# A change to a kernel

A Trainium2 kernel in raw Bass. Each change is traced through the code before it is run; then its result is given, and at the end why.

## The inputs

The reference program's inputs, by name, type and shape:

~~~text
L0_attn_hidden_states: float32 [8, 256, 256]
L0_attn_wq: float32 [256, 2048]
L0_attn_wk: float32 [256, 512]
L0_attn_wv: float32 [256, 512]
L0_attn_wo: float32 [2048, 256]
L0_attn_query_scale: float32 [128]
L0_attn_key_scale: float32 [128]
L0_ffn_Wg: float32 [8, 256, 256]
L0_ffn_Wu: float32 [8, 256, 256]
L0_ffn_Wd: float32 [8, 256, 256]
L0_ffn_Ga: float32 [2, 256, 64]
L0_ffn_Gb: float32 [2, 64, 256]
L0_ffn_Ua: float32 [2, 256, 64]
L0_ffn_Ub: float32 [2, 64, 256]
L0_ffn_Da: float32 [2, 256, 64]
L0_ffn_Db: float32 [2, 64, 256]
L0_ffn_Wr: float32 [256, 8]
L0_ffn_temperature: float32 [1]
L0_c: float32 [8, 256]
L0_wmod: float32 [256, 1536]
~~~

## The kernel

This version passes the check below. Parts that the changes do not touch are left out, as marked.

~~~python
from contextlib import ExitStack
import numpy as np
import concourse.bass as bass
from concourse import mybir
F32 = mybir.dt.float32
F32R = mybir.dt.float32r
ALU = mybir.AluOpType
ACT = mybir.ActivationFunctionType
AX_X = mybir.AxisListType.X
P = 128
B, S, E = 8, 256, 256
H, KV, D = 16, 4, 128
# ... lines 13 to 15 left out
NE, F, R, NL = 8, 256, 64, 2
TT = S // P
KT = E // P
NT = B * TT
SLOTS = H // 2
QKV = (2 * KV + H) * D
CHUNK = 512
CHUNKS = QKV // CHUNK
CENTER = 1.0 / np.e
LOWER, UPPER = 0.5 - float(np.log(4.0 / 3.0)), 0.5
SCALE = 1.0 / float(np.sqrt(D)) / CAP
ORDER = (NL, NL + 1, *range(NL), *range(NL + 2, NE))
# ... lines 28 to 31 left out
NP = len(PROJ)
ROT = [u for u in PROJ if u[0] != "v"]
NR = len(ROT)
NQ = NR - TT
RING = 4
# ... lines 37 to 45 left out
LATE = NT // 4 - 1
TILES = [(e, n) for e in range(2) for n in range(LATE)] + [(0, LATE), (1, LATE)] + [(e, n) for e in range(2, NE) for n in range(NT // 4)]
FIRST_OF = {e: min(m for m, tile in enumerate(TILES) if tile[0] == e) for e in range(NE)}
LAST_OF = {e: max(m for m, tile in enumerate(TILES) if tile[0] == e) for e in range(NE)}
SLOT_UP = {59: [0], 60: [1], 61: [2], 62: [3], 63: [4], 64: [5, 6], 65: [7]}
SLOT_DOWN = {61: [0], 62: [1], 63: [2], 64: [3], 65: [4, 5]}
NEXT = 4
# ... lines 53 to 64 stand in the diff
    return ROT.index(PROJ[p])
def live(s):
    return 0 <= s < ALL
def units_of(s):
    b, i = divmod(s, SLOTS)
    first = [(0, p) for p in FIRST_PROJ.get(s, ())]
    return first + [(b + later, p) for later, p in SLOT_PROJ[i] if 0 < b + later < B]
def turns_of(s):
    b, i = divmod(s, SLOTS)
    first = [(0, r) for r in FIRST_TURN.get(s, ())]
# ... lines 75 to 105 left out
def down_before(d):
    m, half = divmod(d, 2)
    return max((2 * w + half for w in range(m) if TILES[w][1] == TILES[m][1]), default=None)
def build(nc, a, out):
    ctx = ExitStack()
    at = [-(-nc.sbuf_base // 32) * 32]
    def place(name, shape, dt, offset):
        return nc.alloc_sbuf_tensor_at(name, shape, dt, offset=offset)
    def sb(name, shape, dt=F32):
        offset = at[0]
        at[0] += -(-4 * int(np.prod(shape[1:])) // 32) * 32
        return place(name, shape, dt, offset)
    def ps(name, shape):
        return ctx.enter_context(nc.psum_tensor(name, shape, F32))
    def sem(name):
        return ctx.enter_context(nc.semaphore(name))
    with ctx:
        x_all = sb("x_all", [P, NT, E])
# ... lines 124 to 126 left out
        mv2 = sb("mv2", [P, NT, 2])
        veps2 = sb("veps2", [P, NT])
        rstd2 = sb("rstd2", [P, NT])
        wr = sb("wr", [P, KT, NE])
# ... lines 131 to 137 stand in the diff
        stats = sb("stats", [P, TT, 6])
        mv = sb("mv", [P, TT, 2])
        veps = sb("veps", [P, TT])
# ... lines 141 to 149 left out
        wo_at = at[0]
        wo_hi = sb("wo_hi", [P, H, E], F32R)
# ... lines 152 to 164 left out
        probs_at = at[0]
# ... lines 166 to 169 left out
        y_at = at[0]
# ... lines 171 to 173 left out
        w_at = at[0]
# ... lines 175 to 178 left out
        rows_at = at[0]
        rows = sb("rows", [P, RING, 4, D])
        sq_at = at[0]
# ... lines 182 to 187 left out
        raw_at = at[0]
        raw_e = sb("raw_e", [P, 2, 6, F])
        h2f_at = at[0]
        h2f = [sb(f"h2f{b}", [P, KT, S]) for b in range(4)]
        BLOCK, HALF = 4 * KT * CHUNK, 4 * 6 * F
        raw_p = place("raw_p", [P, CHUNKS, KT, CHUNK], F32, wo_at)
        spare = place("spare", [P, 4, 2 * E], F32, h2f_at)
        h2f += [place(f"h2f{b}", [P, KT, S], F32, raw_at + HALF + (b - 4) * BLOCK // 2) for b in (4, 5)]
        h2f += [place("h2f6", [P, KT, S], F32, w_at + 4 * BLOCK + HALF), place("h2f7", [P, KT, S], F32, probs_at)]
        h2_hi = [place(f"h2_hi{n}", [P, KT, 2 * S], F32R, w_at + n * BLOCK) for n in range(4)]
        h2_lo = [place(f"h2_lo{n}", [P, KT, 2 * S], F32R, w_at + (CHUNKS + n) * BLOCK) for n in range(4)]
        we_hi = [place("we_hi0", [P, 6, F], F32R, k_at[0]), place("we_hi1", [P, 6, F], F32R, w_at + 4 * BLOCK)]
        we_lo = [place("we_lo0", [P, 6, F], F32R, k_at[0] + HALF), place("we_lo1", [P, 6, F], F32R, w_at + (CHUNKS + 4) * BLOCK)]
        silu = place("silu", [P, 2, 2 * S], F32, prod_at)
        mid = place("mid", [P, 2, 2 * S], F32, prod_at + 4 * 4 * S)
# ... lines 203 to 214 stand in the diff
        raw_o = raw_e[:].rearrange("p a m f -> p (a m f)").rearrange("p (r k n) -> p r k n", r=RAW_RING, k=KT)
        def raw_w(c):
            kind, n = LOADS[c]
            return raw_p[:, n] if kind == "w" else raw_o[:, n % RAW_RING]
        wmod_sb = x_all[:, TT:TT + 6 * KT, :].rearrange("p (k j) e -> p k (j e)", k=KT)
        grow, gabs, gsgn, gfin = (spare[0:B, n, :] for n in range(4))
        gates_dram = nc.dram_tensor("gate_rows_dram", (B, 2 * E), F32, kind="Internal").ap()
# ... lines 222 to 226 left out
        ps_g = [ps_proj[:, 0, :], ps_s[:, 0, :]]
        ps_u = [ps_proj[:, 1, :], ps_s[:, 1, :]]
        ps_d = [ps_turn[:, 1, :], ps_o[:]]
# ... lines 230 to 239 left out
        out_done = sem("out_done")
# ... lines 241 to 247 left out
        gates_b_in = sem("gates_b_in")
# ... lines 249 to 269 left out
        rope_turned = sem("rope_turned")
# ... lines 271 to 296 left out
        h2_split = sem("h2_split")
        small_in = sem("small_in")
        logits_ready = sem("logits_ready")
        logits_read = sem("logits_read")
        router_act = sem("router_act")
        router = sem("router")
        low_ready = sem("low_ready")
        we_added = sem("we_added")
        we_hi_done = sem("we_hi_done")
        we_split = sem("we_split")
        gu_ready = sem("gu_ready")
        silu_done = sem("silu_done")
        smooth_done = sem("smooth_done")
        mid_done = sem("mid_done")
        mid_hi_done = sem("mid_hi_done")
# ... lines 312 to 318 stand in the diff
        def _(sp):
            sp.dma_start(wmod_sb[:, :, 0:2 * E], a["wmod"][:, :, 0:2 * E]).then_inc(wmod_in[0], 16)
            for c in range(2):
                sp.dma_start(raw_w(c), a["wqkv"][:, LOADS[c][1]]).then_inc(raw_in[c], 16)
            sp.dma_start(ident[:], a["ident"]).then_inc(ident_in, 16)
            sp.dma_start(cs[:], a["cs"]).then_inc(cs_in, 16)
            for c in range(2, CHUNKS):
                sp.dma_start(raw_w(c), a["wqkv"][:, LOADS[c][1]]).then_inc(raw_in[c], 16)
                if c == 3:
                    sp.dma_start(wmod_sb[:, :, 2 * E:], a["wmod"][:, :, 2 * E:]).then_inc(wmod_in[1], 16)
            for c in range(CHUNKS, CHUNKS + RAW_RING):
                sp.dma_start(raw_w(c), a["wo"][:, LOADS[c][1]]).then_inc(raw_in[c], 16)
            sp.wait_ge(mod_rows, 1)
            sp.dma_start(x_all[:, TT:NT, :], a["x"][:, TT:NT, :]).then_inc(x_in[1], 16)
            sp.dma_start(wr[:], a["wr"]).then_inc(small_in, 16)
            sp.dma_start(tri[:], a["tri"]).then_inc(small_in, 16)
            sp.dma_start(temp[:], a["temp"]).then_inc(small_in, 16)
            sp.wait_ge(w_lo_done, CHUNKS + 1)
            sp.dma_start(raw_w(CHUNKS + RAW_RING), a["wo"][:, RAW_RING]).then_inc(raw_in[CHUNKS + RAW_RING], 16)
            sp.wait_ge(gate_rows, 5)
            sp.dma_start(gates_dram, gfin).then_inc(gates_out, 16)
            sp.wait_ge(gates_out, 16)
            def gate(b):
                sp.dma_start(gates_a[:, b % 2, :], gates_dram[b, 0:E].unsqueeze(0).broadcast_to([P, E])).then_inc(gates_in[b % 2], 16)
            def expert(e):
                sp.dma_start(raw_e[:, e % 2], a["we"][:, e]).then_inc(expert_in[e % 2], 16)
            gate(0)
            gate(1)
            sp.wait_ge(w_lo_done, len(LOADS))
            expert(0)
            for b in range(2, B):
# ... lines 350 to 355 stand in the diff
            sp.wait_ge(y_ready, B)
            sp.dma_start(lowA[:], a["lowA"]).then_inc(low_in, 16)
            sp.dma_start(lowB[:], a["lowB"]).then_inc(low_in, 16)
            sp.dma_start(gates_b[:], gates_dram[:, E:2 * E].unsqueeze(0).broadcast_to([P, B, E])).then_inc(gates_b_in, 16)
# ... lines 360 to 369 stand in the diff
                pe.matmul(dst, hi, w_h, start=first, stop=False, skip_group_check=True)
                pe.matmul(dst, hi, w_l, start=False, stop=False, skip_group_check=True)
                return pe.matmul(dst, lo, w_h, start=False, stop=last, skip_group_check=True)
            def modulation_columns(dst, blocks):
                for j, block_of in enumerate(blocks):
                    for et in range(KT):
                        for k in range(KT):
                            at = block_of * E + et * P
                            mm = pe.matmul(dst[:, (2 * j + et) * B:(2 * j + et + 1) * B], wmod_sb[:, k, at:at + P],
                                           scT[:, k, :], start=(j == 0 and et == 0 and k == 0), stop=(k == KT - 1),
                                           skip_group_check=True)
                mm.then_inc(mod_cols, 1)
            def bank_free(n, bank):
# ... lines 383 to 390 left out
                elif kind == "l":
                    pe.wait_ge(logits_read, of[0] + 1)
# ... lines 393 to 398 left out
            def turn_h(b):
# ... lines 400 to 404 left out
                for k in range(KT):
                    for t in range(TT):
                        mm = pe.transpose(ps_turn[:, bank, k * S + t * P:k * S + (t + 1) * P], xn[:, t, k * P:(k + 1) * P], ident[:])
                mm.then_inc(h_turned, 1)
            def turn_rows(b, r):
# ... lines 410 to 412 left out
                for i in range(4):
                    mm = pe.transpose(ps_turn[:, bank, i * P:(i + 1) * P], rows[:, (NR * b + r) % RING, i, :], ident[:])
                mm.then_inc(rope_turned, 1)
            def turn_o(s):
# ... lines 417 to 419 left out
                for t in range(TT):
                    for h in range(2):
                        mm = pe.transpose(ps_turn[:, bank, (2 * t + h) * P:(2 * t + h + 1) * P], o_rows[:, t, h, :], ident[:])
                mm.then_inc(o_turned, 1)
            def project(b, p):
# ... lines 425 to 436 left out
                for k in range(KT):
                    mm = three(ps_proj[:, u % 2, :], h_hi[:, k, t * P:(t + 1) * P], h_lo[:, k, t * P:(t + 1) * P],
                               w_hi[:, c, k, :], w_lo[:, c, k, :], k == 0, k == KT - 1)
                mm.then_inc(proj_ready, 1)
            def scores(s):
# ... lines 442 to 447 left out
                for t in range(TT):
                    q = slice(2 * pair, 2 * pair + 2)
                    mm = three(ps_s[:, t, :], kT_hi[b % 2][:, t, g, :], kT_lo[b % 2][:, t, g, :],
# ... lines 451 to 453 left out
            def weighted(s, t):
# ... lines 455 to 462 left out
                for h in range(2):
                    for k in range(TT):
                        at = (2 * k + h) * S + t * P
                        mm = pe.matmul(ps_o[:, h * (D + 1):(h + 1) * (D + 1)], probs[:, s % 2, at:at + P],
# ... lines 467 to 469 left out
            def out_proj(s):
# ... lines 471 to 476 left out
                for t in range(TT):
                    for h in range(2):
                        mm = three(ps_y[:, t * E:(t + 1) * E], oT_hi[:, t, h, :], oT_lo[:, t, h, :],
# ... lines 480 to 483 left out
            def turn_h2(b):
# ... lines 485 to 487 left out
                for k in range(KT):
                    for t in range(TT):
                        mm = pe.transpose(ps_turn[:, bank, k * S + t * P:k * S + (t + 1) * P], xn[:, t, k * P:(k + 1) * P], ident[:])
                mm.then_inc(h2_turned, 1)
            def router_logits(b):
# ... lines 493 to 496 left out
                for t in range(TT):
                    for k in range(KT):
                        mm = pe.matmul(ps_turn[:, bank, t * NE:(t + 1) * NE], h2f[b][:, k, t * P:(t + 1) * P], wr[:, k, :],
                                       start=(t == 0 and k == 0), stop=(k == KT - 1), skip_group_check=True)
                mm.then_inc(logits_ready, 1)
            def up(g):
# ... lines 503 to 506 left out
                if e == 0:
                    pe.wait_ge(h2_split, 1 + max(BATCH_OF_H2.index(b) for b in (2 * n, 2 * n + 1)))
                pair = up_pair(g)
                if (was := last_with(up_pair, g)) is not None:
                    pe.wait_ge(mid_done, was + 1)
                elif pair == 0:
                    pe.wait_ge(rotated, NR * B)
                else:
                    pe.wait_ge(exp_done, ALL)
                for dst, w0 in ((ps_g[pair], 0), (ps_u[pair], 2)):
                    for k in range(KT):
                        mm = three(dst, we_hi[e % 2][:, w0 + k, f * P:(f + 1) * P], we_lo[e % 2][:, w0 + k, f * P:(f + 1) * P],
                                   h2_hi[n][:, k, :], h2_lo[n][:, k, :], k == 0, k == KT - 1)
                    mm.then_inc(gu_ready, 1)
            def down(d):
                m, half = divmod(d, 2)
                e, n = TILES[m]
                bank = down_bank(d)
                pe.wait_ge(we_split, 3 * e + 3)
                pe.wait_ge(mid_split, 2 * m + 2)
                if (was := last_with(down_bank, d)) is not None:
                    pe.wait_ge(acc_done, 2 * was + 2)
                elif bank == 0:
                    bank_free(len(TURN_LIST), 1)
                else:
# ... lines 532 to 540 stand in the diff
                if i == 0:
                    pe.wait_ge(low_in, 32)
                    pe.wait_ge(y_gated, B)
                elif i == 1:
# ... lines 545 to 547 left out
                for k in range(KT):
                    mm = pe.matmul((ps_y[:], ps_turn[:, 0, :])[i % 2][:, k * F:(k + 1) * F], lowA[:, e, m3, k * P:(k + 1) * P],
                                   lowB[:, e, m3, :], start=(k == 0), stop=True, skip_group_check=True)
                mm.then_inc(low_ready, 1)
# ... lines 552 to 597 left out
            for j, block_of in enumerate((2, 5)):
                for k in range(KT):
                    mm = pe.matmul(ps_y[0:B, j * E:(j + 1) * E], scT[:, k, :],
# ... lines 601 to 622 left out
        def _(act):
# ... lines 624 to 629 left out
            def split_w(c):
                kind, n = LOADS[c]
                dst = w_hi[:, n] if kind == "w" else wo_hi[:, 4 * n:4 * n + 4, :].rearrange("p (k h) e -> p k (h e)", k=KT)
# ... lines 633 to 665 left out
            def k_head(b, r):
# ... lines 667 to 672 left out
                act.activation(kT_hi[b % 2][:, r], ps_turn[:, bank, :].rearrange("p (h q) -> p h q", h=KV), ACT.Copy,
                               scale=kcol[:, 0:1]).then_inc(k_hi, 1)
# ... lines 675 to 711 left out
            def split_e(e, m3):
                sl = slice(2 * m3, 2 * m3 + 2)
                if e in LOW:
                    act.wait_ge(we_added, 3 * LOW[e] + m3 + 1)
                else:
                    act.wait_ge(expert_in[e % 2], 16 * (e // 2 + 1))
                if e == 0:
                    act.wait_ge(pv_ready, TT * SLOTS * (B - 1))
                elif e == 1:
                    act.wait_ge(proj_ready, NP * B)
                elif m3 < 2:
                    act.wait_ge(gu_ready, 4 * LAST_OF[e - 2] + 4)
                else:
                    act.wait_ge(down_ready, 2 * LAST_OF[e - 2] + 2)
                act.activation(we_hi[e % 2][:, sl, :], raw_e[:, e % 2, sl, :], ACT.Copy).then_inc(we_hi_done, 1)
            def gate_of(g):
                f, pair = g % 2, up_pair(g)
                act.wait_ge(gu_ready, 2 * g + 1)
                if g >= 2:
                    act.wait_ge(mid_done, g - 1)
                if g < SMOOTH:
                    act.activation(silu[:, f, :], ps_g[pair], ACT.Tanh, scale=0.5).then_inc(silu_done, 1)
                else:
                    act.activation(silu[:, f, :], ps_g[pair], ACT.Silu).then_inc(silu_done, 1)
            def mid_head(g):
                m, f = divmod(g, 2)
                act.wait_ge(mid_done, g + 1)
# ... lines 739 to 753 stand in the diff
                    soft(s)
                if live(s - 2):
                    o_head(s - 2)
# ... lines 757 to 760 left out
                for bb, p in units[:1]:
                    square(bb, p)
                for bb, r in turns[:1]:
                    turned(bb, r)
                for bb, p in units[1:]:
                    square(bb, p)
                for bb, r in turns[1:]:
                    turned(bb, r)
                for g in SLOT_UP.get(s, ())[:1]:
                    gate_of(g)
                if (b2 := second(s, 5)) is not None:
# ... lines 772 to 774 left out
                for b2 in SLOT_H2.get(s, ()):
                    h2_head(b2)
                for e, m3 in SLOT_EXPERT.get(s, ()):
                    split_e(e, m3)
                for g in SLOT_UP.get(s, ())[:1]:
# ... lines 780 to 788 stand in the diff
            def columns(n, src):
                cols = src[:, 0:4 * B].rearrange("p (j b) -> p b j", b=B)
                act.wait_ge(mod_cols, n + 1)
# ... lines 792 to 805 left out
            for m in range(NEXT, len(TILES)):
                gate_of(2 * m)
                if m == NEXT + 1:
                    h2_head(B - 1)
                gate_of(2 * m + 1)
                if m == NEXT:
                    modulate2(B - 1)
                mid_head(2 * m)
# ... lines 814 to 823 stand in the diff
                dve.wait_ge(x_in[0] if b == 0 else x_in[1], 16)
                if b:
                    dve.wait_ge(ln_rstd, b)
                for t in range(TT):
                    dve.bn_stats(stats[:, t, :], x_all[:, TT * b + t, :]).then_inc(ln_dve, 1)
# ... lines 829 to 833 left out
            def norm_rows(b):
# ... lines 835 to 839 left out
                for t in range(TT):
                    dve.tensor_scalar(xn[:, t, :], x_all[:, TT * b + t, :], mv[:, t, 0:1], rstd[:, t:t + 1],
                                      ALU.subtract, ALU.mult).then_inc(ln_done, 1)
# ... lines 843 to 851 left out
            def rotate(b, p):
# ... lines 853 to 856 left out
                src = ps_proj[:, (NP * b + p) % 2, :].rearrange("p (h d) -> p h d", h=4).unsqueeze(1).broadcast_to([P, 2, 4, D])
# ... lines 858 to 872 left out
            def turned_tail(b, r):
                kind, g, t = ROT[r]
                bank = bank_of(("r", b, r))
                src = ps_turn[:, bank, :].rearrange("p (h q) -> p h q", h=4)
                if kind == "k":
                    dve.wait_ge(k_hi, TT * b + r + 1)
                    dve.scalar_tensor_tensor(kT_lo[b % 2][:, r], src, kcol[:, 0:1], kT_hi[b % 2][:, r],
                                             ALU.mult, ALU.subtract).then_inc(k_split, 1)
                else:
                    q = slice(t * P, (t + 1) * P)
                    dve.wait_ge(q_hi, NQ * b + r - TT + 1)
                    dve.tensor_tensor(qT_lo[g % 2][:, :, q], src, qT_hi[g % 2][:, :, q], ALU.subtract).then_inc(q_split, 1)
            def normalise(s, t):
                o = ps_o[:, 0:2 * (D + 1)].rearrange("p (h d) -> p h d", h=2)
                dve.wait_ge(pv_ready, TT * s + t + 1)
                dve.reciprocal(rden[:, t, :], o[:, :, D]).then_inc(rden_done, 1)
# ... lines 889 to 891 left out
                dve.tensor_tensor(o_rows[:, t], o[:, :, 0:D], rden[:, t, :].unsqueeze(2).broadcast_to([P, 2, D]),
                                  ALU.mult).then_inc(o_rows_ready, 1)
            def o_tail(s):
                bank = bank_of(("o", s))
# ... lines 896 to 906 stand in the diff
                dve.wait_ge(x_updated, b + 1)
                for t in range(TT):
                    dve.bn_stats(stats2[:, t, :], x_all[:, TT * b + t, :]).then_inc(x2_stats, 1)
# ... lines 910 to 913 left out
            def gate_values():
                dve.wait_ge(gate_rows, 1)
                dve.scalar_tensor_tensor(gabs, grow, -1.0, grow, ALU.mult, ALU.max).then_inc(gate_rows, 1)
                dve.tensor_scalar(gsgn, grow, 0.0, 2.0, ALU.is_ge, ALU.mult).then_inc(gate_rows, 1)
                dve.wait_ge(gate_rows, 3)
                dve.tensor_scalar(gsgn, gsgn, -1.0, None, ALU.add).then_inc(gate_rows, 1)
                dve.wait_ge(gate_rows, 4)
                dve.scalar_tensor_tensor(gfin, gabs, 0.25, gsgn, ALU.max, ALU.mult).then_inc(gate_rows, 1)
            def second_rows(b):
                dve.wait_ge(ln2_rstd, b + 1)
                dve.wait_ge(h_turned, min(b + 3, B))
                for t in range(TT):
                    tt = TT * b + t
                    dve.tensor_scalar(xn[:, t, :], x_all[:, tt, :], mv2[:, tt, 0:1], rstd2[:, tt:tt + 1],
                                      ALU.subtract, ALU.mult).then_inc(ln2_done, 1)
            def read_logits(b):
                bank = bank_of(("l", b))
                dve.wait_ge(logits_ready, b + 1)
                dve.tensor_copy(r_log[:, TT * b:TT * b + TT, :],
                                ps_turn[:, bank, 0:TT * NE].rearrange("p (t e) -> p t e", e=NE)).then_inc(logits_read, 1)
            def h2_tail(b):
                cols = slice(b % 2 * S, (b % 2 + 1) * S)
                dve.wait_ge(h2_hi_done, 1 + BATCH_OF_H2.index(b))
                dve.tensor_tensor(h2_lo[b // 2][:, :, cols], h2f[b][:], h2_hi[b // 2][:, :, cols], ALU.subtract).then_inc(h2_split, 1)
            def fold(i):
                low, m3 = divmod(i, 3)
                e = [of for of, n in LOW.items() if n == low][0]
                sl = slice(2 * m3, 2 * m3 + 2)
                dve.wait_ge(expert_in[e % 2], 16 * (e // 2 + 1))
# ... lines 943 to 953 stand in the diff
                dve.wait_ge(silu_done, g + 1)
                if g >= 2:
                    dve.wait_ge(mid_split, g - 1)
                if g < SMOOTH:
                    dve.scalar_tensor_tensor(mid[:, f, :], silu[:, f, :], 1.0, ps_g[pair], ALU.add, ALU.mult).then_inc(smooth_done, 1)
                    dve.wait_ge(smooth_done, g + 1)
                    dve.tensor_tensor(mid[:, f, :], ps_u[pair], mid[:, f, :], ALU.mult).then_inc(mid_done, 1)
                else:
                    dve.tensor_tensor(mid[:, f, :], ps_u[pair], silu[:, f, :], ALU.mult).then_inc(mid_done, 1)
            def mid_tail(g):
                m, f = divmod(g, 2)
                dve.wait_ge(mid_hi_done, g + 1)
                if g < SMOOTH:
                    dve.scalar_tensor_tensor(mid_lo[:, m % 2, f, :], mid[:, f, :], 0.5, mid_hi[:, m % 2, f, :],
                                             ALU.mult, ALU.subtract).then_inc(mid_split, 1)
                else:
                    dve.tensor_tensor(mid_lo[:, m % 2, f, :], mid[:, f, :], mid_hi[:, m % 2, f, :], ALU.subtract).then_inc(mid_split, 1)
            def accumulate(d):
# ... lines 972 to 1053 stand in the diff
                    o_tail(s - 2)
                for bb, p in pending:
                    inverse(bb, p)
                if live(s - 1):
                    normalise(s - 1, 1)
                for bb, p in units[:1]:
                    rotate(bb, p)
                for bb, r in turns[:1]:
                    turned_tail(bb, r)
                for bb, p in units[:1]:
                    inverse(bb, p)
                for bb, p in units[1:]:
# ... lines 1066 to 1071 stand in the diff
                    norm_rows(b + 1)
                if (b2 := second(s, 4)) is not None:
                    second_rows(b2)
                if (b2 := second(s, 6)) is not None:
# ... lines 1076 to 1080 left out
                for c in SLOT_SPLIT.get(s, ()):
                    split_w(c)
                for g in SLOT_UP.get(s, ())[:1]:
# ... lines 1084 to 1097 stand in the diff
                return units[1:]
            norm_stats(0)
            norm_rows(0)
            dve.wait_ge(qks_in, 16)
            dve.scalar_tensor_tensor(kcol[:], qks[:, 0:1], SCALE, qks[:, 1:2], ALU.mult, ALU.mult).then_inc(prologue_done, 1)
# ... lines 1103 to 1106 left out
            split_w(1)
            pending = []
            for s in range(FIRST, LAST + 1):
# ... lines 1110 to 1115 stand in the diff
                product(2 * m)
                if m == NEXT:
                    second_rows(B - 1)
                product(2 * m + 1)
                mid_tail(2 * m)
                mid_tail(2 * m + 1)
                if m == NEXT + 1:
                    h2_tail(B - 1)
# ... lines 1124 to 1141 stand in the diff
                pool.wait_ge(ln_dve, 4 * b + 4)
                if b:
                    pool.wait_ge(ln_done, 2 * b)
                pool.tensor_tensor(veps[:], mv[:, :, 1], powers[:, 8:8 + TT], ALU.add).then_inc(veps_done, 1)
                pool.wait_ge(veps_done, b + 1)
                pool.tensor_tensor(rstd[:], veps[:], powers[:, 4:4 + TT], ALU.pow).then_inc(ln_rstd, 1)
            def inv_std2(b):
                part = slice(TT * b, TT * b + TT)
                pool.wait_ge(x2_aggr, TT * b + TT)
                pool.tensor_tensor(veps2[:, part], mv2[:, part, 1], powers[:, 8:8 + TT], ALU.add).then_inc(ln2_veps, 1)
                pool.wait_ge(ln2_veps, b + 1)
                pool.tensor_tensor(rstd2[:, part], veps2[:, part], powers[:, 4:4 + TT], ALU.pow).then_inc(ln2_rstd, 1)
            def norm_of(b, p):
# ... lines 1155 to 1162 left out
                pool.tensor_tensor(roote[:, n % 2, :], root[:, n % 2, :], powers[:, 12:16], ALU.add).then_inc(eps_added, 1)
            def unit_rows(b, p):
# ... lines 1165 to 1170 left out
                pool.tensor_tensor(whole, whole, turned, ALU.add).then_inc(rot_sum, 1)
                pool.wait_ge(rot_sum, n + 1)
                pool.wait_ge(rnorm_ready, n + 1)
                if n >= RING:
                    pool.wait_ge(rope_turned, n + 1 - RING)
                pool.tensor_tensor(rows[:, n % RING], prod[:, n % 2, 0], rnorm[:, n % 2, :].unsqueeze(2).broadcast_to([P, 4, D]),
                                   ALU.mult).then_inc(rows_ready, 1)
            def apply_mask(s):
                cross = [probs[:, s % 2, at:at + 2 * S].rearrange("p (h q) -> p h q", h=2) for at in (0, 2 * S)]
                pool.wait_ge(exp_done, s + 1)
                late, early = cross[0][:, :, P:S], cross[1][:, :, 0:P]
                pool.affine_select(late, late, pattern=[[0, 2], [-1, P]], base=0, channel_multiplier=1,
# ... lines 1183 to 1188 stand in the diff
                if i == 1 and 0 <= b < B - 1:
                    inv_std(b + 1)
                if (b2 := second(s, 4)) is not None:
                    inv_std2(b2)
                for bb, p in pending:
                    unit_rows(bb, p)
                if live(s):
                    apply_mask(s)
                for bb, p in units[:1]:
                    norm_of(bb, p)
# ... lines 1199 to 1204 stand in the diff
            pool.wait_ge(powers_in, 16)
            inv_std(0)
            pending = []
# ... lines 1208 to 1213 stand in the diff
    ang = np.outer(np.arange(S, dtype=np.float32), inv_freq).astype(np.float32)
    ang = np.concatenate([ang, ang], axis=-1)
    cos, sin = np.cos(ang).astype(np.float32), np.sin(ang).astype(np.float32)
    sin[:, half:] *= -1.0
    powers = np.empty((P, 16), np.float32)
    powers[:, :4], powers[:, 4:8], powers[:, 8:12], powers[:, 12:] = 0.5, -0.5, LN_EPS, EPS
    number = np.array(ORDER)
    tri = np.ascontiguousarray(np.broadcast_to((number[None, :] < number[:, None]).astype(np.float32), (P, NE, NE)))
    return {
        "cs": np.ascontiguousarray(np.stack([cos, sin], axis=1).reshape(TT, P, 2, D).transpose(1, 0, 2, 3)),
        "powers": powers, "tri": tri, "ident": np.eye(P, dtype=np.float32),
# ... lines 1225 to 1256 left out
~~~

## The check

Each version is built for the chip and then run in the instruction-level simulator with its race detector on. The run must end, and the outputs must be finite and agree with the reference within bounds. A version can fail by a data race, a semaphore race, a deadlock, NaN or inf, wrong values, a read of memory that it has not written, or a refusal by the build. The simulator fills memory that was never written with NaN and refuses most reads of bytes that still belong to an earlier tile.

## Change 1, to the kernel above

~~~diff
--- before.py
+++ after.py
@@ -53,12 +53,14 @@
 SMOOTH = 14
 SLOT_H2 = {56: [0], 57: [1], 59: [2, 4], 60: [3, 5], 63: [6]}
 SLOT_EXPERT = {57: [(0, 0)], 58: [(0, 1)], 60: [(0, 2)], 62: [(1, 0), (1, 1)], 63: [(1, 2)]}
-SLOT_ROUTE = {59: [0], 60: [1, 2]}
-LATE_ROUTE = {NEXT + 1: [0], NEXT + 2: [1, 2]}
-LOW_STEPS = {NEXT + 1: [0], NEXT + 2: [1, 2], NEXT + 4: [3], NEXT + 5: [4, 5]}
-EXPERT_STEPS = {FIRST_OF[e] - 1 if e == 2 else FIRST_OF[e] - 2: [e] for e in range(2, NE)}
-TOKENS = (slice(0, 4 * LATE), slice(4 * LATE, NT))
-STEPS = 28
+ROUTE_FROM = {g: 16 * g + 24 for g in range(LATE)}
+SLOT_ROUTE = {ROUTE_FROM[g] + at: (g, n) for g in range(LATE) for n, at in enumerate((0, 2, 4, 5, 6))}
+SLOT_ROUTE_EXP = {ROUTE_FROM[g] + at: (g, n) for g in range(LATE) for n, at in enumerate((1, 3))}
+LATE_ROUTE = {NEXT + 1: [0], NEXT + 2: [1, 2, 3, 4]}
+LOW_STEPS = {NEXT + 1: [0, 1], NEXT + 2: [2], NEXT + 4: [3], NEXT + 5: [4, 5]}
+EXPERT_STEPS = {FIRST_OF[e] - 2: [(e, 0), (e, 1), (e, 2)] for e in range(3, NE)}
+EXPERT_STEPS |= {FIRST_OF[2] - 2: [(2, 0), (2, 1)], FIRST_OF[2] - 1: [(2, 2)]}
+STEPS = 27
 BATCH_OF_H2 = [b for s in sorted(SLOT_H2) for b in SLOT_H2[s]] + [B - 1]
 SHARED = 60
 def rot_of(p):
@@ -131,7 +133,8 @@
         temp = sb("temp", [P, 1])
         tri = sb("tri", [P, NE, NE])
         r_log = sb("r_log", [P, NT, NE])
-        r_fb = sb("r_fb", [P, NT, NE])
+        r_a, r_b, r_c, r_w, r_fb = (sb(f"r_{v}", [P, 4, NE]) for v in ("a", "b", "c", "w", "fb"))
+        r_s = sb("r_s", [P, 8, 4])
         r_wf = sb("r_wf", [P, NT, NE])
         kcol = sb("kcol", [P, 1])
         stats2 = sb("stats2", [P, TT, 6])
@@ -203,12 +206,9 @@
         mid_hi = place("mid_hi", [P, 2, 2, 2 * S], F32R, rows_at)
         mid_lo = place("mid_lo", [P, 2, 2, 2 * S], F32R, sq_at)
         acc = [place(f"acc{n}", [P, 4, E], F32, offset) for n, offset in enumerate((hf_at, qT_at, qT_at + 4 * 4 * E, k_at[1]))]
-        r_at = w_at + (CHUNKS + 4) * BLOCK + HALF
-        r_a, r_b, r_c, r_w = (place(f"r_{v}", [P, NT, NE], F32, r_at + n * 4 * NT * NE) for n, v in enumerate("abcw"))
-        EARLY = 4 * LATE
-        r_gt = [place("r_gt0", [P, EARLY, NE, NE], F32, rows_at + BLOCK), place("r_gt1", [P, 4, NE, NE], F32, probs_at + BLOCK)]
-        r_eq = [place("r_eq0", [P, EARLY, NE, NE], F32, sq_at + BLOCK), place("r_eq1", [P, 4, NE, NE], F32, probs_at + BLOCK + 1024)]
-        r_s = [place("r_s0", [P, 8, NT], F32, y_at), place("r_s1", [P, 8, NT], F32, probs_at + BLOCK + 2048)]
+        r_gt = [place(f"r_gt{n}", [P, 4, NE, NE], F32, offset) for n, offset in enumerate((raw_at + 10240, h2f_at, probs_at + BLOCK))]
+        r_eq = [place(f"r_eq{n}", [P, 4, NE, NE], F32, offset + 1024) for n, offset in enumerate((raw_at + 10240, h2f_at, probs_at + BLOCK))]
+        part = place("part", [P, 2, E], F32, h2f_at + 2048)
         lowA = place("lowA", [R, NL, 3, E], F32, wo_at)
         lowB = place("lowB", [R, NL, 3, E], F32, wo_at + 4 * NL * 3 * E)
         gates_b = place("gates_b", [P, B, E], F32, wo_at + 4 * H * E)
@@ -312,7 +312,10 @@
         mid_split = sem("mid_split")
         down_ready = sem("down_ready")
         acc_done = sem("acc_done")
-        final_mul = sem("final_mul")
+        last_ready = sem("last_ready")
+        base_mul = sem("base_mul")
+        base_done = sem("base_done")
+        part_done = sem("part_done")
         final_add = sem("final_add")
         block = ctx.enter_context(nc.Block())
         @block.sync
@@ -350,6 +353,7 @@
                 sp.wait_ge(y_gated, b - 1)
                 gate(b)
             sp.wait_ge(h2_split, 1 + max(BATCH_OF_H2.index(b) for b in (4, 5)))
+            sp.wait_ge(router, 2 * STEPS)
             expert(1)
             sp.wait_ge(we_split, 3)
             expert(2)
@@ -360,10 +364,13 @@
             for e in range(3, NE):
                 sp.wait_ge(we_split, 3 * (e - 1))
                 expert(e)
-            for n in range(4):
-                sp.wait_ge(final_add, n + 1)
+            for n in range(LATE):
+                sp.wait_ge(final_add, 4 * n + 4)
                 sp.dma_start(out[:, 4 * n:4 * n + 4, :], acc[n][:]).then_inc(out_done, 16)
-            sp.wait_ge(out_done, 64)
+            for at_t in range(4):
+                sp.wait_ge(final_add, 4 * LATE + at_t + 1)
+                sp.dma_start(out[:, 4 * LATE + at_t, :], acc[LATE][:, at_t, :]).then_inc(out_done, 16)
+            sp.wait_ge(out_done, 16 * (LATE + 4))
         @block.tensor
         def _(pe):
             def three(dst, hi, lo, w_h, w_l, first, last):
@@ -532,9 +539,15 @@
                     pe.wait_ge(o_rows_ready, TT * ALL)
                 for t in range(2):
                     at_t = slice((2 * half + t) * P, (2 * half + t + 1) * P)
+                    dst = ps_d[bank][:, t * E:(t + 1) * E]
+                    if d == 2 * len(TILES) - 1 and t == 1:
+                        mm.then_inc(last_ready, 1)
+                        pe.wait_ge(mid_done, d)
+                        dst = ps_g[1][:, 0:E]
                     for f in range(2):
-                        mm = three(ps_d[bank][:, t * E:(t + 1) * E], mid_hi[:, m % 2, f, at_t], mid_lo[:, m % 2, f, at_t],
-                                   we_hi[e % 2][:, 4 + f, :], we_lo[e % 2][:, 4 + f, :], t == 0 and f == 0, f == 1)
+                        mm = three(dst, mid_hi[:, m % 2, f, at_t], mid_lo[:, m % 2, f, at_t],
+                                   we_hi[e % 2][:, 4 + f, :], we_lo[e % 2][:, 4 + f, :],
+                                   f == 0 and (t == 0 or d == 2 * len(TILES) - 1), f == 1)
                 mm.then_inc(down_ready, 1)
             def low_rank(i):
                 e, m3 = divmod(i, 3)
@@ -739,15 +752,14 @@
                 if m >= 2:
                     act.wait_ge(down_ready, 2 * m - 2)
                 act.activation(mid_hi[:, m % 2, f, :], mid[:, f, :], ACT.Copy, scale=0.5 if g < SMOOTH else 1.0).then_inc(mid_hi_done, 1)
-            def route(part, stage):
-                tt, base = TOKENS[part], STEPS * part
+            def route(g, stage):
                 if stage == 0:
-                    act.wait_ge(router, base + 3)
-                    act.activation(r_b[:, tt, :], r_a[:, tt, :], ACT.Exp, scale=-1.0).then_inc(router_act, 1)
-                else:
-                    act.wait_ge(router, base + 9)
-                    act.activation(r_w[:, tt, :], r_c[:, tt, :], ACT.Exp, scale=-1.0 / 0.1).then_inc(router_act, 1)
-                    act.activation(r_fb[:, tt, :], r_c[:, tt, :], ACT.Exp, scale=-1.0 / 0.3).then_inc(router_act, 1)
+                    act.wait_ge(router, STEPS * g + 2)
+                    act.activation(r_b[:], r_a[:], ACT.Exp, scale=-1.0).then_inc(router_act, 1)
+                else:
+                    act.wait_ge(router, STEPS * g + 8)
+                    act.activation(r_w[:], r_c[:], ACT.Exp, scale=-1.0 / 0.1).then_inc(router_act, 1)
+                    act.activation(r_fb[:], r_c[:], ACT.Exp, scale=-1.0 / 0.3).then_inc(router_act, 1)
             def slot(s):
                 units, turns = units_of(s), turns_of(s)
                 if live(s):
@@ -780,9 +792,8 @@
                     mid_head(g)
                 for c in SLOT_SPLIT.get(s, ()):
                     split_w(c)
-                for stage in SLOT_ROUTE.get(s, ()):
-                    if stage < 2:
-                        route(0, stage)
+                if s in SLOT_ROUTE_EXP:
+                    route(*SLOT_ROUTE_EXP[s])
                 for g in SLOT_UP.get(s, ())[1:]:
                     gate_of(g)
                     mid_head(g)
@@ -814,10 +825,9 @@
                 mid_head(2 * m + 1)
                 for stage in LATE_ROUTE.get(m, ()):
                     if stage < 2:
-                        route(1, stage)
-                for e in EXPERT_STEPS.get(m, ()):
-                    for m3 in range(3):
-                        split_e(e, m3)
+                        route(LATE, stage)
+                for e, m3 in EXPERT_STEPS.get(m, ()):
+                    split_e(e, m3)
         @block.vector
         def _(dve):
             def norm_stats(b):
@@ -896,11 +906,12 @@
                 dve.wait_ge(o_hi, s + 1)
                 dve.tensor_tensor(oT_lo[:].rearrange("p t h q -> p (t h q)"), ps_turn[:, bank, :],
                                   oT_hi[:].rearrange("p t h q -> p (t h q)"), ALU.subtract).then_inc(o_split, 1)
-            def residual(b):
+            def gate_y(b):
                 dve.wait_ge(gates_in[b % 2], 16 * (b // 2 + 1))
                 dve.wait_ge(y_ready, b + 1)
                 ga = gates_a[:, b % 2, :].unsqueeze(1).broadcast_to([P, TT, E])
                 dve.tensor_tensor(ygated[:], ps_y[:].rearrange("p (t e) -> p t e", t=TT), ga, ALU.mult).then_inc(y_gated, 1)
+            def residual(b):
                 dve.wait_ge(y_gated, b + 1)
                 xb = x_all[:, TT * b:TT * b + TT, :]
                 dve.tensor_tensor(xb, xb, ygated[:], ALU.add).then_inc(x_updated, 1)
@@ -943,11 +954,6 @@
                 dve.wait_ge(low_ready, i + 1)
                 dve.tensor_tensor(raw_e[:, e % 2, sl, :], (ps_y[:], ps_turn[:, 0, :])[i % 2].rearrange("p (k f) -> p k f", k=2),
                                   raw_e[:, e % 2, sl, :], ALU.add).then_inc(we_added, 1)
-            def split_e(e, m3):
-                sl = slice(2 * m3, 2 * m3 + 2)
-                dve.wait_ge(we_hi_done, 3 * e + m3 + 1)
-                dve.tensor_tensor(we_lo[e % 2][:, sl, :], raw_e[:, e % 2, sl, :], we_hi[e % 2][:, sl, :],
-                                  ALU.subtract).then_inc(we_split, 1)
             def product(g):
                 f, pair = g % 2, up_pair(g)
                 dve.wait_ge(gu_ready, 2 * g + 2)
@@ -972,82 +978,82 @@
                 m, half = divmod(d, 2)
                 e, n = TILES[m]
                 bank = down_bank(d)
-                dve.wait_ge(down_ready, d + 1)
-                dve.wait_ge(router, STEPS * (2 if n == LATE else 1))
+                dve.wait_ge(down_ready, d + 1) if d < 2 * len(TILES) - 1 else dve.wait_ge(last_ready, 1)
+                dve.wait_ge(router, STEPS * (n + 1))
+                if e == NE - 1:
+                    dve.wait_ge(base_done, 2 * n + half + 1)
                 for t in range(2):
                     at_t = 2 * half + t
                     w = r_wf[:, 4 * n + at_t, e:e + 1]
                     src = ps_d[bank][:, t * E:(t + 1) * E]
-                    if (was := down_before(d)) is None:
+                    if e == NE - 1:
+                        if d == 2 * len(TILES) - 1 and t == 1:
+                            src = ps_g[1][:, 0:E]
+                            dve.wait_ge(down_ready, d + 1)
+                        number = 4 * n + at_t
+                        dve.scalar_tensor_tensor(part[:, t, :], src, w, gates_b[:, 2 * n + half, :], ALU.mult, ALU.mult).then_inc(part_done, 1)
+                        dve.wait_ge(part_done, number + 1)
+                        dve.tensor_tensor(acc[n][:, at_t, :], acc[n][:, at_t, :], part[:, t, :], ALU.add).then_inc(final_add, 1)
+                    elif (was := down_before(d)) is None:
                         dve.tensor_scalar(acc[n][:, at_t, :], src, w, None, ALU.mult).then_inc(acc_done, 1)
                     else:
                         dve.wait_ge(acc_done, 2 * was + t + 1)
                         dve.scalar_tensor_tensor(acc[n][:, at_t, :], src, w, acc[n][:, at_t, :], ALU.mult, ALU.add).then_inc(acc_done, 1)
-            def finish(n):
-                dve.wait_ge(acc_done, 4 * (len(TILES) - 3 + n))
-                dve.wait_ge(gates_b_in, 16)
-                for bb in range(2):
-                    sl = slice(2 * bb, 2 * bb + 2)
-                    gb = gates_b[:, 2 * n + bb, :].unsqueeze(1).broadcast_to([P, TT, E])
-                    dve.tensor_tensor(acc[n][:, sl, :], acc[n][:, sl, :], gb, ALU.mult).then_inc(final_mul, 1)
-                dve.wait_ge(final_mul, 2 * n + 2)
-                dve.tensor_tensor(acc[n][:], acc[n][:], x_all[:, 4 * n:4 * n + 4, :], ALU.add).then_inc(final_add, 1)
             count = [0]
-            def route(part, stage):
-                tt = TOKENS[part]
-                width = tt.stop - tt.start
-                gt, eq, sums = r_gt[part], r_eq[part], r_s[part][:, :, tt]
-                ra, rb, rc, rw, rf, wf = (r[:, tt, :] for r in (r_a, r_b, r_c, r_w, r_fb, r_wf))
+            def route(g, stage):
+                gt, eq = r_gt[max(g - 1, 0)], r_eq[max(g - 1, 0)]
+                logits, wf = r_log[:, 4 * g:4 * g + 4, :], r_wf[:, 4 * g:4 * g + 4, :]
                 def step(instruction):
                     count[0] += 1
                     instruction.then_inc(router, 1)
                     dve.wait_ge(router, count[0])
                 def per_tile(v):
-                    return sums[:, v, :].unsqueeze(2).broadcast_to([P, width, NE])
+                    return r_s[:, v, :].unsqueeze(2).broadcast_to([P, 4, NE])
+                fb_j = r_fb[:].unsqueeze(2).broadcast_to([P, 4, NE, NE])
+                fb_e = r_fb[:].unsqueeze(3).broadcast_to([P, 4, NE, NE])
                 if stage == 0:
                     dve.wait_ge(small_in, 48)
-                    dve.wait_ge(logits_read, (tt.stop + 1) // TT)
-                    step(dve.reciprocal(sums[:, 0, 0:1], temp[:]))
-                    step(dve.tensor_scalar(rc, r_log[:, tt, :], sums[:, 0, 0:1], None, ALU.mult))
-                    step(dve.tensor_scalar(ra, rc, -80.0, None, ALU.max))
+                    dve.wait_ge(logits_read, 2 * g + 2)
+                    step(dve.reciprocal(r_s[:, 0, 0:1], temp[:]))
+                    step(dve.tensor_scalar(r_a[:], logits, r_s[:, 0, 0:1], -80.0, ALU.mult, ALU.max))
                 elif stage == 1:
-                    dve.wait_ge(router_act, 3 * part + 1)
-                    step(dve.tensor_scalar(rc, rb, 1.0, None, ALU.add))
-                    step(dve.reciprocal(ra, rc))
-                    step(dve.tensor_scalar(rb, ra, -CENTER, None, ALU.add))
-                    step(dve.scalar_tensor_tensor(rc, rb, -1.0, rb, ALU.mult, ALU.max))
-                    step(dve.tensor_scalar(rb, ra, LOWER, None, ALU.is_ge))
-                    step(dve.scalar_tensor_tensor(wf, ra, UPPER, rb, ALU.is_le, ALU.mult))
-                else:
-                    dve.wait_ge(router_act, 3 * part + 3)
-                    step(dve.tensor_tensor(rb, rw, wf, ALU.mult))
-                    step(dve.tensor_reduce(sums[:, 1, :], rb, AX_X, ALU.add))
-                    step(dve.tensor_scalar(sums[:, 2, :], sums[:, 1, :], 1e-8, None, ALU.is_lt))
-                    fb_j = rf.unsqueeze(2).broadcast_to([P, width, NE, NE])
-                    fb_e = rf.unsqueeze(3).broadcast_to([P, width, NE, NE])
-                    if part == 0:
-                        dve.wait_ge(rope_turned, NR * B)
+                    dve.wait_ge(router_act, 3 * g + 1)
+                    step(dve.tensor_scalar(r_c[:], r_b[:], 1.0, None, ALU.add))
+                    step(dve.reciprocal(r_a[:], r_c[:]))
+                    step(dve.tensor_scalar(r_b[:], r_a[:], -CENTER, None, ALU.add))
+                    step(dve.scalar_tensor_tensor(r_c[:], r_b[:], -1.0, r_b[:], ALU.mult, ALU.max))
+                    step(dve.tensor_scalar(r_b[:], r_a[:], LOWER, None, ALU.is_ge))
+                    step(dve.scalar_tensor_tensor(wf, r_a[:], UPPER, r_b[:], ALU.is_le, ALU.mult))
+                elif stage == 2:
+                    dve.wait_ge(router_act, 3 * g + 3)
+                    step(dve.tensor_tensor(r_b[:], r_w[:], wf, ALU.mult))
+                    step(dve.tensor_reduce(r_s[:, 1, :], r_b[:], AX_X, ALU.add))
+                    step(dve.tensor_scalar(r_s[:, 2, :], r_s[:, 1, :], 1e-8, None, ALU.is_lt))
+                    if g == 2:
+                        dve.wait_ge(h2_split, 1)
                     step(dve.tensor_tensor(gt[:], fb_j, fb_e, ALU.is_gt))
                     step(dve.tensor_tensor(eq[:], fb_j, fb_e, ALU.is_equal))
-                    step(dve.tensor_tensor(eq[:], eq[:], tri[:].unsqueeze(1).broadcast_to([P, width, NE, NE]), ALU.mult))
+                elif stage == 3:
+                    step(dve.tensor_tensor(eq[:], eq[:], tri[:].unsqueeze(1).broadcast_to([P, 4, NE, NE]), ALU.mult))
                     step(dve.tensor_tensor(gt[:], gt[:], eq[:], ALU.add))
-                    step(dve.tensor_reduce(ra, gt[:], AX_X, ALU.add))
-                    step(dve.scalar_tensor_tensor(rc, ra, 1.5, rf, ALU.is_lt, ALU.mult))
-                    step(dve.tensor_reduce(sums[:, 3, :], rc, AX_X, ALU.add))
-                    step(dve.tensor_scalar(sums[:, 4, :], sums[:, 3, :], 1e-8, None, ALU.max))
-                    step(dve.reciprocal(sums[:, 5, :], sums[:, 4, :]))
-                    step(dve.tensor_tensor(sums[:, 6, :], sums[:, 5, :], sums[:, 2, :], ALU.mult))
-                    step(dve.tensor_tensor(ra, rc, per_tile(6), ALU.mult))
-                    step(dve.tensor_tensor(rc, ra, rb, ALU.add))
-                    step(dve.tensor_reduce(sums[:, 1, :], rc, AX_X, ALU.add))
-                    step(dve.tensor_scalar(sums[:, 3, :], sums[:, 1, :], 1e-8, None, ALU.max))
-                    step(dve.reciprocal(sums[:, 4, :], sums[:, 3, :]))
-                    step(dve.tensor_tensor(wf, rc, per_tile(4), ALU.mult))
+                    step(dve.tensor_reduce(r_a[:], gt[:], AX_X, ALU.add))
+                    step(dve.scalar_tensor_tensor(r_c[:], r_a[:], 1.5, r_fb[:], ALU.is_lt, ALU.mult))
+                    step(dve.tensor_reduce(r_s[:, 3, :], r_c[:], AX_X, ALU.add))
+                    step(dve.tensor_scalar(r_s[:, 4, :], r_s[:, 3, :], 1e-8, None, ALU.max))
+                else:
+                    step(dve.reciprocal(r_s[:, 5, :], r_s[:, 4, :]))
+                    step(dve.tensor_tensor(r_s[:, 6, :], r_s[:, 5, :], r_s[:, 2, :], ALU.mult))
+                    step(dve.tensor_tensor(r_a[:], r_c[:], per_tile(6), ALU.mult))
+                    step(dve.tensor_tensor(r_c[:], r_a[:], r_b[:], ALU.add))
+                    step(dve.tensor_reduce(r_s[:, 1, :], r_c[:], AX_X, ALU.add))
+                    step(dve.tensor_scalar(r_s[:, 3, :], r_s[:, 1, :], 1e-8, None, ALU.max))
+                    step(dve.reciprocal(r_s[:, 4, :], r_s[:, 3, :]))
+                    step(dve.tensor_tensor(wf, r_c[:], per_tile(4), ALU.mult))
             def slot(s, pending):
                 b, i = divmod(s, SLOTS)
                 units, turns = units_of(s), turns_of(s)
                 if i == 2 and 1 <= b <= B:
-                    residual(b - 1)
+                    gate_y(b - 1)
                 if live(s - 1):
                     normalise(s - 1, 0)
                 if live(s - 2):
@@ -1066,6 +1072,8 @@
                     rotate(bb, p)
                 for bb, r in turns[1:]:
                     turned_tail(bb, r)
+                if i == 2 and 1 <= b <= B:
+                    residual(b - 1)
                 if i == 0 and 0 <= b < B - 1:
                     norm_stats(b + 1)
                 if i == 1 and 0 <= b < B - 1:
@@ -1084,14 +1092,12 @@
                     product(g)
                 for b2 in SLOT_H2.get(s, ()):
                     h2_tail(b2)
-                for e, m3 in SLOT_EXPERT.get(s, ()):
-                    split_e(e, m3)
                 for g in SLOT_UP.get(s, ())[:1]:
                     mid_tail(g)
                 for d in SLOT_DOWN.get(s, ()):
                     accumulate(d)
-                for stage in SLOT_ROUTE.get(s, ()):
-                    route(0, stage)
+                if s in SLOT_ROUTE:
+                    route(*SLOT_ROUTE[s])
                 for g in SLOT_UP.get(s, ())[1:]:
                     product(g)
                     mid_tail(g)
@@ -1110,6 +1116,7 @@
                 pending = slot(s, pending)
                 if s == 4:
                     gate_values()
+            gate_y(B - 1)
             residual(B - 1)
             aggregate(B - 1)
             for m in range(NEXT, len(TILES)):
@@ -1124,18 +1131,12 @@
                     read_logits(B - 1)
                 accumulate(2 * m - 2)
                 accumulate(2 * m - 1)
-                if (n := m - 1 - (len(TILES) - 4)) >= 0:
-                    finish(n)
-                for stage in LATE_ROUTE.get(m, ()):
-                    route(1, stage)
                 for i in LOW_STEPS.get(m, ()):
                     fold(i)
-                for e in EXPERT_STEPS.get(m, ()):
-                    for m3 in range(3):
-                        split_e(e, m3)
+                for stage in LATE_ROUTE.get(m, ()):
+                    route(LATE, stage)
             accumulate(2 * len(TILES) - 2)
             accumulate(2 * len(TILES) - 1)
-            finish(3)
         @block.gpsimd
         def _(pool):
             def inv_std(b):
@@ -1183,6 +1184,22 @@
                                    compare_op=ALU.is_ge, fill=zero).then_inc(masked, 1)
                 pool.affine_select(early, early, pattern=[[0, 2], [1, P]], base=0, channel_multiplier=-1,
                                    compare_op=ALU.is_ge, fill=zero).then_inc(masked, 1)
+            def split_e(e, m3):
+                sl = slice(2 * m3, 2 * m3 + 2)
+                pool.wait_ge(we_hi_done, 3 * e + m3 + 1)
+                pool.tensor_tensor(we_lo[e % 2][:, sl, :], raw_e[:, e % 2, sl, :], we_hi[e % 2][:, sl, :],
+                                   ALU.subtract).then_inc(we_split, 1)
+            def rest_of_output(n):
+                m = len(TILES) - 8 + n
+                pool.wait_ge(acc_done, 4 * m + 4)
+                pool.wait_ge(gates_b_in, 16)
+                for half in range(2):
+                    sl = slice(2 * half, 2 * half + 2)
+                    gb = gates_b[:, 2 * n + half, :].unsqueeze(1).broadcast_to([P, TT, E])
+                    pool.tensor_tensor(acc[n][:, sl, :], acc[n][:, sl, :], gb, ALU.mult).then_inc(base_mul, 1)
+                    pool.wait_ge(base_mul, 2 * n + half + 1)
+                    pool.tensor_tensor(acc[n][:, sl, :], acc[n][:, sl, :], x_all[:, 4 * n + 2 * half:4 * n + 2 * half + 2, :],
+                                       ALU.add).then_inc(base_done, 1)
             def slot(s, pending):
                 b, i = divmod(s, SLOTS)
                 units = units_of(s)
@@ -1199,6 +1216,8 @@
                     unit_rows(bb, p)
                 for bb, p in units[1:]:
                     norm_of(bb, p)
+                for e, m3 in SLOT_EXPERT.get(s, ()):
+                    split_e(e, m3)
                 return units[1:]
             pool.memset(probs[:, 0, 0:P], 0.0).then_inc(zeroed, 1)
             zero = pool.to_reg(0.0)
@@ -1208,6 +1227,11 @@
             for s in range(FIRST, LAST + 1):
                 pending = slot(s, pending)
             inv_std2(B - 1)
+            for m in range(NEXT, len(TILES)):
+                for e, m3 in EXPERT_STEPS.get(m, ()):
+                    split_e(e, m3)
+            for n in range(4):
+                rest_of_output(n)
 def tables():
     half = D // 2
     inv_freq = (np.float32(1.0) / np.float32(10000.0) ** (np.arange(half, dtype=np.float32) / np.float32(half))).astype(np.float32)
~~~

### Trace

1. The diff, in order.
- Constants: ROUTE_FROM, SLOT_ROUTE, SLOT_ROUTE_EXP, LATE_ROUTE, LOW_STEPS, EXPERT_STEPS; STEPS 28 to 27.
- Router buffers: r_a, r_b, r_c, r_w, r_fb become [P,4,NE], r_s [P,8,4]; r_gt/r_eq sit at raw_at+10240, h2f_at and probs_at+BLOCK; `part` sits at h2f_at+2048.
- Semaphores: final_mul goes; last_ready, base_mul, base_done and part_done come.
- SP: expert(1) also waits for router; seven output DMAs replace four.
- PE `down`: the t = 1 part of the last half-tile goes to ps_g[1].
- ACT: route per group, split_e per (e, m3).
- DVE: residual is split in two, its split_e removed; accumulate finishes expert 7, finish removed, route in five stages, fold before route.
- Pool: split_e and rest_of_output added.

2. Schedule numbers. LATE = 3. TILES has 6 + 2 + 24 = 32 entries; FIRST_OF[2] = 8, [3] = 12, [7] = 28; LAST_OF[0] = 6. EXPERT_STEPS puts e=2 at m=6 and 7, and e=3 at 10, up to e=7 at 26. Tiles 24..27 are expert index 6, tiles 28..31 are index 7.

3. Does STEPS = 27 match the route? Stage 0 has 2 steps, stage 1 has 6 (8), stage 2 has 5 (13), stage 3 has 6 (19), stage 4 has 8 (27). ACT waits for `STEPS * g + 2` and `STEPS * g + 8`, the ends of stages 0 and 1. router_act rises 3 per group, matching 3g+1 and 3g+3. The counts agree.

4. Are shared r_* tiles reused too early? ACT writes r_b for group g+1 after router 27(g+1)+2, so after all steps of group g. DVE rewrites r_c in stage 3 after `router_act, 3 * g + 3`, when both Exp reads have ended. r_b is made in stage 2 and read in stage 4, with no write between. Each step waits for its own increment. Closed.

5. New places. BLOCK = 4096, HALF = 6144. r_gt0 and r_eq0 take raw_at+10240..12288, the tail of raw_e slot 1; h2f5 ends at raw_at+10240. The load of expert 1 over them waits for `router, 2 * STEPS` = 54, the end of group 1. Group 2 uses h2f0's 2048 bytes after `h2_split, 1`, which is batch 0 in BATCH_OF_H2; logits reads of batch 0 came earlier. `part` covers h2f1, last read before expert 7. The split schedule for wo and `second` are left out, so the exact slots of the older reads cannot be recomputed here.

6. The Pool split. Pool waits `we_hi_done, 3 * e + m3 + 1`, which ACT raises after its own waits on the old readers (pv_ready, proj_ready, gu_ready, down_ready). Pool therefore inherits the release of we_lo. It reads and writes SBUF only, as the Trainium skill page "GPSIMD Engine Reference" requires by denying that engine PSUM. SP reloads raw_e[1] for e=3 after we_split 6, and raw_e[0] for e=4 after 9. Sound.

7. Expert 2 around the folds. DVE at m=5 does folds 0 and 1, at m=6 fold 2, then route(3, 1..4). ACT at m=6 runs route(3, 1), then split_e(2,0) and (2,1), needing we_added 1 and 2; at m=7 it needs 3. No loop appears. low_rank(1)'s wait and the PE's order around it are left out.

8. The residual split. gate_y stays at the top of the slot, residual comes after the rotations; normalise, o_tail, rotate and turned_tail do not wait for x_updated. After the loop gate_y(B-1) precedes residual(B-1). No harm seen.

9. Pool's base. rest_of_output(n) has m = 24+n, the tile (6, n), and waits `acc_done, 4 * m + 4`: 100, 104, 108, 112. DVE's tiles 0..27 give 28 × 4 = 112 increments, so all four waits can be met. base_mul and base_done count 2n+half+1 on both sides, up to 8. The wait in accumulate is on the same number.

10. Who else counts acc_done? In the new accumulate the branch `if e == NE - 1:` increments part_done and final_add only. The two lines with `.then_inc(acc_done, 1)` stand in the other branches, so d = 56..63 add nothing and acc_done ends at 112. Earlier, those eight halves added 16, to 128.

11. Does anything wait above 112? `down` still holds, outside the hunk:
`if (was := last_with(down_bank, d)) is not None: pe.wait_ge(acc_done, 2 * was + 2)`
It guards reuse of a ps_d bank. First trips take the other branches. Middle, assuming alternating banks: d=20, was=18, wait 38, met by the accumulates of d ≤ 18. d=56 has was=54, wait 110; d=57 has was=55, wait 112: both met. d=58 has was=56, wait 114, which can never be met.

12. Could down_bank, whose body is left out, avoid that? ps_d has two entries, `[ps_turn[:, 1, :], ps_o[:]]`. The eight halves 56..63 use two banks, so by the third at the latest some d has was ≥ 56 and waits for at least 114. Could a hidden line increment acc_done? accumulate's own `acc_done, 2 * was + t + 1` and Pool's 4m+4 count exactly two per half, all from the accumulate shown in full; an extra source would undo those guards. The last half's redirection to ps_g[1] comes after this wait, so it gives no escape.

13. The result of the stuck wait. PE stops in down(58). down_ready stays at 58, so DVE's accumulate(58), waiting for 59, never starts. final_add cannot reach its later values, SP waits for final_add forever. Nothing else in the block raises acc_done.

14. Remaining places. The last half: `mm.then_inc(last_ready, 1)` is on the t=0 result, ps_g[1] is written after `mid_done, d` with d = 63, and a fresh start flag clears that bank. f == 0 restarts only at d = 63. `out_done, 16 * (LATE + 4)` = 112 matches seven DMAs. Persistent SBUF grows by 256 bytes (five tiles of 128 and r_s of 128, in place of 512); the total cannot be formed from the printed lines. tensor_scalar with one pointer and one immediate fits what the Trainium skill page "DVE: scalar operands, raw-bit mode, write accounting and state across instructions" states, as an immediate is fp32 whatever the other scalar.

15. Weighing. No earlier race or wrong operand was found. The wait for acc_done ≥ 114 against a final 112 holds on every schedule. The forecast is a hang in the last expert's down projections.

Verdict before the run: it deadlocks (chance of passing: 3 in 100).

### Result

The version deadlocked.

~~~text
DeadlockException: Deadlock detected!
simulate(): machine quiescent with 29 timeline(s) still parked — deadlock:
  core 0 I-10478: parked on SemWait { wait: SyncWait { sync_type: semaphore, id: 196, ant_name: Some("down_ready"), wait_mode: sem_ge_imm, wait_value: Some(59), wait_reg: None }, receive_overhead_ns: 11 }
  core 0 I-11778: parked on SemWait { wait: SyncWait { sync_type: semaphore, id: 96, ant_name: Some("barrier_Pool_Activation_PE_DVE_SP_gather"), wait_mode: sem_ge_imm, wait_value: Some(4), wait_reg: None }, receive_overhead_ns: 8 }
  core 0 I-214: parked on SemWait { wait: SyncWait { sync_type: semaphore, id: 202, ant_name: Some("final_add"), wait_mode: sem_ge_imm, wait_value: Some(8), wait_reg: None }, receive_overhead_ns: 0 }
  core 0 I-6006: parked on SemWait { wait: SyncWait { sync_type: semaphore, id: 197, ant_name: Some("acc_done"), wait_mode: sem_ge_imm, wait_value: Some(114), wait_reg: None }, receive_overhead_ns: 29 }
  core 0 I-7687: pa
~~~

## Trying a fix

Step 11 found this fault: the message's PE wait, `acc_done` 114, is `down(58)` reusing half 56's bank, while `down_ready` 59 and `final_add` 8 are its DVE and SP consequences. The message is cut. For expert 7, `part_done` marks the PSUM read, so PE must count that.

~~~diff
--- before.py
+++ after.py
@@ -533,5 +533,8 @@
                 pe.wait_ge(mid_split, 2 * m + 2)
                 if (was := last_with(down_bank, d)) is not None:
-                    pe.wait_ge(acc_done, 2 * was + 2)
+                    if was < 2 * FIRST_OF[NE - 1]:
+                        pe.wait_ge(acc_done, 2 * was + 2)
+                    else:
+                        pe.wait_ge(part_done, 2 * was + 2 - 4 * FIRST_OF[NE - 1])
                 elif bank == 0:
                     bank_free(len(TURN_LIST), 1)
~~~

`FIRST_OF[7]` is 28, so half 56 maps to `part_done` 2 and half 61 to 12; each count ends on the second DVE read of that bank. DVE raises it in order, without needing the next down projection. No storage is added. The remaining risk is a fault hidden behind the hang: the `ps_g[1]` half, the final sums or the seven output transfers. `mid_split` 64 already orders the `ps_g[1]` reuse, so passing is likely. Chance of passing: 88 in 100.

The patched version passed the check.

The run confirms the cause and that the patched program ends with the expected outputs in the simulator; it was not run on a chip. The patch cures the fault: the PE again waits for the DVE read of the bank that it overwrites. It keeps all of the change and adds no order beyond that reuse. The try takes `was` from `last_with` and `down_bank`, whose bodies are left out, and its naming of half 61 as the last one waited for assumes alternating banks. The redirected last half was run only together with the rest, so it is not proven alone.

## Why change 1 failed

A `wait_ge` can end only if the increments that the code supplies, without needing that wait to end first, add up to at least the value it names. Before the change every half went through a branch that raised `acc_done`, so one formula served all bank reuses. A chip would hang too, since no instruction supplies the missing increments; the Trainium skill page "Debugging Trainium Hangs" lists unsatisfiable semaphore waits as a cause.

The trace in hindsight. The forecast was right, and by the real cause. Steps 10 and 11 decided it, and step 12 closed the left-out `down_bank` by counting eight halves on two banks. Step 11 assumed alternating banks; the message bears this out at half 58.

Step 14 is false in "f == 0 restarts only at d = 63": the flag is `f == 0 and (t == 0 or d == 2 * len(TILES) - 1)`, so every half starts at t = 0, and only the t = 1 start is limited to 63. Step 14 also leans on `mid_done, d`, whose 63 does not count the last product; that is enough, as the last product (g = 63) reads the other pair, and the earlier wait in `down`, `pe.wait_ge(mid_split, 2 * m + 2)`, asks for 64 and covers even that one. Steps 5, 7 and 8 rest partly on left-out lines; the patched version keeps those changes and passes, which settles their doubts for the simulator only.

To carry over. When a change takes increments away from a semaphore, for example through a new branch that signals other semaphores, recount the old semaphore and compare the count with every wait on it, including bank-reuse waits on another engine outside the diff.
